# A change to a kernel

A Trainium2 kernel in raw Bass. Each change is traced through the code before it is run; then its result is given, and at the end why.

## The inputs

From the reference program:

~~~python
kernel_name = 'mk_xattn_seq_d1_seqx_r2_13e2b8'
_drawn_inputs = setup_inputs
def setup_inputs(seed: int=0):
    np.random.seed(seed)
    _w = jnp.asarray
    def _rec_inputs():
        import jax
        import jax.numpy as jnp
        _rk = jax.random.key(seed)
        x = -0.0002928 + 1 * jax.random.normal(jax.random.fold_in(_rk, 1), (8, 1024, 512), jnp.float32)
        _lenS = 1024 - jax.random.randint(jax.random.fold_in(_rk, 7), (8,), 0, max(1, 1024 // 4) + 1, jnp.int32)
        _lenS2 = 64 - jax.random.randint(jax.random.fold_in(_rk, 8), (8,), 0, max(1, 64 // 4) + 1, jnp.int32)
        _ctx_1024P = jax.random.normal(jax.random.fold_in(_rk, 11), (8, 16, 512), jnp.float32)
        _ctx_1024c = jax.random.dirichlet(jax.random.fold_in(_rk, 511), 0.3 * jnp.ones((16,), jnp.float32), (8, 64))
        _ctx_1024t = jnp.einsum('bsk,bkd->bsd', _ctx_1024c, _ctx_1024P)
        _ctx_1024t = _ctx_1024t * jax.lax.rsqrt(jnp.mean(jnp.square(_ctx_1024t)) + 1e-12) * 0.953939
        ctx_1024 = -1.39393e-06 + 0.999914 * (_ctx_1024t + 0.3 * jax.random.normal(jax.random.fold_in(_rk, 611), (8, 64, 512), jnp.float32))
        return (x, ctx_1024)
    x, ctx_1024 = _rec_inputs()
    def _L0_xattn_setup():
        import jax, jax.numpy as jnp
        import numpy as np
        D_MODEL = 512
        NUM_HEADS = 16
        D_K = D_MODEL // NUM_HEADS
        LN_EPS = 1e-05
        key = jax.random.key(seed)
        ks = jax.random.split(key, 9)
        B, S = (2, 1024)
        scale = 1.0 / np.sqrt(D_MODEL)
        return {'query': jax.random.normal(ks[0], (B, S, D_MODEL), jnp.float32), 'key': jax.random.normal(ks[1], (B, S, D_MODEL), jnp.float32), 'value': jax.random.normal(ks[2], (B, S, D_MODEL), jnp.float32), 'w_q': jax.random.normal(ks[3], (D_MODEL, D_MODEL), jnp.float32) * scale, 'w_k': jax.random.normal(ks[4], (D_MODEL, D_MODEL), jnp.float32) * scale, 'w_v': jax.random.normal(ks[5], (D_MODEL, D_MODEL), jnp.float32) * scale, 'w_o': jax.random.normal(ks[6], (D_MODEL, D_MODEL), jnp.float32) * scale, 'b_o': jnp.zeros((D_MODEL,), jnp.float32), 'ln_gamma': jnp.ones((D_MODEL,), jnp.float32), 'ln_beta': jnp.zeros((D_MODEL,), jnp.float32)}
    _L0_xattn_all = _L0_xattn_setup()
    _L0_xattn_in = {k: v for k, v in _L0_xattn_all.items() if k in ('w_q', 'w_k', 'w_v', 'w_o', 'b_o', 'ln_gamma', 'ln_beta')}
    del _L0_xattn_all
    return {'x': x, 'ctx_1024': ctx_1024, 'L0_xattn_w_q': _L0_xattn_in['w_q'], 'L0_xattn_w_k': _L0_xattn_in['w_k'], 'L0_xattn_w_v': _L0_xattn_in['w_v'], 'L0_xattn_w_o': _L0_xattn_in['w_o'], 'L0_xattn_b_o': _L0_xattn_in['b_o'], 'L0_xattn_ln_gamma': _L0_xattn_in['ln_gamma'], 'L0_xattn_ln_beta': _L0_xattn_in['ln_beta']}
def setup_inputs(seed=0):
    import zlib
    import numpy as np
    out = dict(_drawn_inputs(seed))
    spreads = {'L0_xattn_b_o': (0.0, 0.1),
     'L0_xattn_ln_gamma': (1.0, 0.2),
     'L0_xattn_ln_beta': (0.0, 0.1)}
    factors = {}
    for name, (base, spread) in spreads.items():
        noise = np.random.default_rng([zlib.crc32(name.encode()), seed]).standard_normal(out[name].shape)
        drawn = base * np.exp(spread * noise) if base else spread * noise
        out[name] = jnp.asarray(drawn.astype(out[name].dtype))
    for name, factor in factors.items():
        out[name] = (out[name] * factor).astype(out[name].dtype)
    return out
~~~

## The kernel

This version passes the check below. Parts that the changes do not touch are left out, as marked.

~~~python
from contextlib import ExitStack
import concourse.bass as bass
from concourse import mybir
def cross_attention_kernel(nc, xT, x, ctxT, wqT, wkT, wvT, woT, b_o, gamma, beta, out):
    fp32, fp32r = mybir.dt.float32, mybir.dt.float32r
    ALU, ACT, AX = mybir.AluOpType, mybir.ActivationFunctionType, mybir.AxisListType
    P = 128
    DM, ROWS = xT.shape
    CTX_ROWS = ctxT.shape[1]
    BATCHES, HEADS = 8, 16
    KEYS = CTX_ROWS // BATCHES
    DK = DM // HEADS
    KT = DM // P
    CHUNK = 512
    CHUNKS = ROWS // CHUNK
    G = KT
    SLOTS = CHUNKS * G
    TILES = ROWS // P
# ... lines 19 to 24 stand in the diff
    assert CHUNKS == 2 * BATCHES and 2 * KEYS == P and KT * P == DM and TILES == SLOTS and DK == 32
    def wait(eng, sem, value):
        if value > 0:
            eng.wait_ge(sem, value)
    xT_v = xT.rearrange("(k p) n -> k p n", p=P)
    ctxT_v, wqT_v, wkT_v, wvT_v, woT_v = (
        a.rearrange("(k p) n -> k p n", p=P) for a in (ctxT, wqT, wkT, wvT, woT))
    with ExitStack() as ctx:
        def sb(name, shape, dt, stack=ctx):
            return stack.enter_context(nc.sbuf_tensor(name, shape, dt))
        def sem(name):
            return ctx.enter_context(nc.semaphore(name))
        def tiled(names, dt, stack=ctx):
# ... lines 38 to 45 stand in the diff
        kbd_hi, kbd_lo = sb("kbd_hi", [P, 2, G, P], fp32r), sb("kbd_lo", [P, 2, G, P], fp32r)
        gamma_row, beta_row, bias_row = (sb(n, [P, DM], fp32) for n in ("gamma_row", "beta_row", "bias_row"))
        signs = sb("signs", [P, 2, KEYS], fp32)
        select = sb("select", [P, P], fp32r)
# ... lines 50 to 66 stand in the diff
            wk_lo, wk_hi, ctx_lo, ctx_hi = tiled(("wk_lo", "wk_hi", "ctx_lo", "ctx_hi"), fp32r, first)
        c_hi, c_lo = [None, None], [None, None]
        for odd in range(2):
            c_hi[odd] = sb(f"c_hi{odd}", [P, G, CHUNK], fp32r)
            c_lo[odd] = sb(f"c_lo{odd}", [P, G, CHUNK], fp32r)
        def ps(name, banks):
            return ctx.enter_context(nc.psum_tensor(name, [P, banks, 512], fp32))
        ps_s, ps_c, ps_q, ps_o = ps("ps_s", 4), ps("ps_c", 2), ps("ps_q", 1), ps("ps_o", 1)
        def out_bank(i):
            return (ps_q if i >= TILES - OUT_LAG and i % 2 else ps_o)[:, 0, :]
        ctx_loaded, wk_loaded, wv_loaded, wq_loaded, wo_loaded = (
# ... lines 78 to 84 stand in the diff
        select_filled = sem("select_filled")
        first_keys_hi_done, first_keys_lo_done = sem("first_keys_hi_done"), sem("first_keys_lo_done")
        keys_product, keys_hi_done, keys_lo_done = sem("keys_product"), sem("keys_hi_done"), sem("keys_lo_done")
        values_product, even_values_done, odd_values_done = (
            sem("values_product"), sem("even_values_done"), sem("odd_values_done"))
        kbd_filled = [sem(f"kbd_filled{s}") for s in range(2)]
        ctx_hi_done, wk_hi_done, wq_hi_done, wv_hi_done, wo_hi_done = (
            sem(f"{n}_hi_done") for n in ("ctx", "wk", "wq", "wv", "wo"))
        ctx_lo_done, wk_lo_done, wq_lo_done, wv_lo_done, wo_lo_done = (
            sem(f"{n}_lo_done") for n in ("ctx", "wk", "wq", "wv", "wo"))
        x_hi_done, x_lo_done = sem("x_hi_done"), sem("x_lo_done")
        q_product, q_hi_done, q_lo_done = sem("q_product"), sem("q_hi_done"), sem("q_lo_done")
        scores_done, turned_done, half_max_done = sem("scores_done"), sem("turned_done"), sem("half_max_done")
        upper_max_done, row_max_done, max_hi_done = sem("upper_max_done"), sem("row_max_done"), sem("max_hi_done")
        max_lo_done, max_turned_done, max_rows_filled = (
            sem("max_lo_done"), sem("max_turned_done"), sem("max_rows_filled"))
        first_halves_done = sem("first_halves_done")
        shifted_done, exp_done = sem("shifted_done"), sem("exp_done")
        c_product, log_sum_done, inverse_done, c_raw_done = (
            sem(n) for n in ("c_product", "log_sum_done", "inverse_done", "c_raw_done"))
        c_hi_done, c_lo_done = sem("c_hi_done"), sem("c_lo_done")
        o_product, z_done, stats_done, mean_var_done = (
            sem(n) for n in ("o_product", "z_done", "stats_done", "mean_var_done"))
        log_var_done, rstd_done, shift_done, normed_done, scaled_done, y_done = (
            sem(n) for n in ("log_var_done", "rstd_done", "shift_done", "normed_done", "scaled_done", "y_done"))
        last_scaled_done, last_y_done = sem("last_scaled_done"), sem("last_y_done")
# ... lines 111 to 121 left out
        def _(sp):
# ... lines 123 to 136 left out
            sp.wait_ge(consts_done, 1)
            for pair in range(2):
                for part in range(2):
                    for head in range(2):
                        row = 64 * pair + 8 * part + 4 * head + pair
                        sp.dma_start(select[row:row + 1, KEYS * head:KEYS * (head + 1)].bitcast(fp32),
                                     signs[0:1, part, :]).then_inc(select_filled, 16)
            for u in range(KT, SPLIT_AHEAD + 3):
                sp.wait_ge(x_lo_done, u - KT + 1)
# ... lines 146 to 194 stand in the diff
        def _(pe):
            def three_passes(dst, pairs, first=True, last=True):
                passes = [p for (l_hi, l_lo), (r_hi, r_lo) in pairs
                          for p in ((l_lo, r_hi), (l_hi, r_lo), (l_hi, r_hi))]
                for n, (lhs, rhs) in enumerate(passes):
                    mm = nc.tensor.matmul(dst, lhs, rhs, start=(first and n == 0),
                                          stop=(last and n == len(passes) - 1))
                return mm
# ... lines 203 to 205 left out
            for k in range(KT):
                pe.wait_ge(ctx_lo_done, k + 1)
                pe.wait_ge(wk_lo_done, k + 1)
                for g in range(G):
                    dims = slice(g * P, (g + 1) * P)
                    mm = three_passes(ps_s[:, g, :], [((wk_hi[:, k, dims], wk_lo[:, k, dims]),
                                                       (ctx_hi[:, k, :], ctx_lo[:, k, :]))],
                                      first=(k == 0), last=(k == KT - 1))
                    if k == KT - 1:
                        mm.then_inc(keys_product, 1)
            def project_queries(n):
                c, g = divmod(n, G)
                wait(pe, q_lo_done, n)
                if g == 0 and c > 0:
                    pe.wait_ge(x_lo_done, KT * (c + 1))
                for k in range(KT):
                    if n == 0:
                        pe.wait_ge(x_lo_done, k + 1)
                        pe.wait_ge(wq_lo_done, k + 1)
                    mm = three_passes(ps_q[:, 0, :], [
                        ((wq_hi[:, k, g * P:(g + 1) * P], wq_lo[:, k, g * P:(g + 1) * P]),
                         (x_hi[:, c % 2, k, :], x_lo[:, c % 2, k, :]))], first=(k == 0), last=(k == KT - 1))
                mm.then_inc(q_product, 1)
            def project_values(b2):
# ... lines 230 to 232 left out
                for k in range(KT):
                    if b2 == 0:
                        pe.wait_ge(wv_lo_done, k + 1)
                    mm = three_passes(ps_o[:, 0, :], [((ctx_hi[:, k, keys], ctx_lo[:, k, keys]),
                                                       (wv_hi[:, k, :], wv_lo[:, k, :]))],
                                      first=(k == 0), last=(k == KT - 1))
                mm.then_inc(values_product, 1)
            def score(n):
                b, g, s = n // PER_BATCH, n % G, n % 2
                wait(pe, q_lo_done, n + 1)
# ... lines 243 to 245 left out
                elif n % PER_BATCH == 0:
                    pe.wait_ge(kbd_filled[b % 2], 16 * 8 * ((b + 1) // 2))
                wait(pe, exp_done, n - 1)
# ... lines 249 to 255 stand in the diff
                if n == 0:
                    pe.wait_ge(select_filled, 16 * 8)
                pe.wait_ge(max_rows_filled, 64 * (n + 1))
                for pair in range(2):
                    rows = slice(64 * pair, 64 * (pair + 1))
                    mm = nc.tensor.matmul(ps_s[:, 2 * (n % 2) + pair, :], select[rows, :], max_rows[rows, :],
                                          start=False, stop=True, skip_group_check=True)
                mm.then_inc(shifted_done, 1)
            def combine_values(n):
                b, g = n // PER_BATCH, n % G
                pe.wait_ge(exp_done, n + 1)
                wait(pe, c_raw_done, n)
# ... lines 268 to 271 left out
                for what in range(2):
                    for pair in range(2):
                        for head in range(2):
                            rows, col = slice(64 * head, 64 * (head + 1)), 64 * (what ^ head) + 32 * pair
                            mm = nc.tensor.matmul(ps_c[col:col + DK, head, :],
# ... lines 277 to 283 stand in the diff
                elif i < TILES - OUT_LAG:
                    pe.wait_ge(z_done, i)
# ... lines 286 to 298 stand in the diff
                lower, upper = slice(0, 64), slice(64, 128)
                dims, tile = slice(g * P, (g + 1) * P), slice(t * P, (t + 1) * P)
                w, x_ = (wq_hi, wq_lo), (x_hi, x_lo)
                cx, wo = (c_hi[oc % 2], c_lo[oc % 2]), (wo_hi, wo_lo)
                def query(half, k, step):
                    l, r = ((1, 0), (0, 1), (0, 0))[step]
                    return nc.tensor.matmul(ps_q[:, 0, :], w[l][half, k, dims], x_[r][half, qc % 2, k, :],
# ... lines 306 to 312 left out
                if not second:
# ... lines 314 to 319 left out
                    for k in range(KT):
# ... lines 321 to 324 left out
                        for step in range(3):
                            query(lower, k, step)
                            mm = output(upper, k, step)
                    mm.then_inc(first_halves_done, 1)
                else:
                    pe.wait_ge(first_halves_done, i + 1)
                    for k in range(KT):
                        for step in range(3):
                            mm_q, mm_o = query(upper, k, step), output(lower, k, step)
                            if k == KT - 1 and step == 2:
# ... lines 335 to 368 stand in the diff
            nc.scalar.preload_act_table_set("natural_log_exp_and_others")
            def to_hi(dst, src):
                return nc.scalar.activation(dst, src, ACT.Copy)
            def split_hi(hi, raw, k, loaded, done, value=16):
                act.wait_ge(loaded[k], value)
                to_hi(hi[:, k, :], raw[:, k, :]).then_inc(done, 1)
            def split_x(u):
                c, k = divmod(u, KT)
                act.wait_ge(xT_loaded[k], 16 * (c + 1))
                if k == 0:
                    wait(act, q_product, KT * (c - 1))
                to_hi(x_hi[:, c % 2, k, :], xT_raw[:, k, :]).then_inc(x_hi_done, 1)
            def even_values(b2):
                act.wait_ge(values_product, b2 + 1)
                for head in range(2):
# ... lines 384 to 392 stand in the diff
                nc.scalar.activation(max_hl[:, 1, :], max_hl[:, 0, :].bitcast(fp32), ACT.Identity, scale=-1.0
                                     ).then_inc(max_hi_done, 1)
            def log_sums(n):
                act.wait_ge(c_product, n + 1)
                wait(act, c_raw_done, n)
                nc.scalar.activation(inverse[0:64, :], ps_c[64:128, 0, :], ACT.Ln)
                nc.scalar.activation(inverse[64:128, :], ps_c[0:64, 1, :], ACT.Ln).then_inc(log_sum_done, 1)
            def invert_sums(n):
                act.wait_ge(log_sum_done, n + 1)
                nc.scalar.activation(inverse[:, :], inverse[:, :], ACT.Exp, scale=-1.0).then_inc(inverse_done, 1)
            def context_to_hi(n):
                c, g = divmod(n, G)
                if n == 0:
                    act.wait_ge(keys_product, G)
                if n == G:
                    act.wait_ge(values_product, KT)
                if g == 0:
                    wait(act, o_product, G * (c - 1))
# ... lines 411 to 429 stand in the diff
                wait(act, c_product, n - 1)
                nc.scalar.activation(probs[:, n % 2, :, :], ps_s[:, 2 * (n % 2):2 * (n % 2) + 2, :], ACT.Exp,
                                     scale=SCALE).then_inc(exp_done, 1)
# ... lines 433 to 435 left out
            for k in range(KT):
                split_hi(wq_hi, wq_raw, k, wq_loaded, wq_hi_done)
            for u in range(KT):
                split_x(u)
            for g in range(G):
                act.wait_ge(keys_product, g + 1)
                to_hi(keys_hi[:, :, g, :], ps_s[:, g, :].rearrange("p (b k) -> p b k", k=KEYS)).then_inc(keys_hi_done, 1)
            act.wait_ge(keys_zeroed, 2)
            act.wait_ge(keys_hi_done, G)
            for j in range(4):
                to_hi(key_blocks(kbd_hi, 0, j), keys_hi[DK * j:DK * (j + 1), 0, :, :].bitcast(fp32)
                      ).then_inc(first_keys_hi_done, 1)
            queries_to_hi(0)
# ... lines 449 to 456 stand in the diff
                split_x(t + SPLIT_AHEAD)
# ... lines 458 to 513 stand in the diff
                return nc.vector.tensor_tensor(dst, whole, hi.bitcast(fp32), ALU.subtract)
            def split_lo(raw, hi, lo, k, hi_done, lo_done):
                dve.wait_ge(hi_done, k + 1)
                to_lo(lo[:, k, :], raw[:, k, :], hi[:, k, :]).then_inc(lo_done, 1)
            def odd_values(b2):
                dve.wait_ge(values_product, b2 + 1)
                for head in range(2):
                    nc.vector.tensor_copy(values[64 * head:64 * (head + 1), 2 * b2 + 1, :, :, :],
# ... lines 522 to 528 stand in the diff
                split_lo(ctx_raw, ctx_hi, ctx_lo, k, ctx_hi_done, ctx_lo_done)
                split_lo(wk_raw, wk_hi, wk_lo, k, wk_hi_done, wk_lo_done)
            for k in range(KT):
                split_lo(wq_raw, wq_hi, wq_lo, k, wq_hi_done, wq_lo_done)
            for k in range(KT):
                dve.wait_ge(x_hi_done, k + 1)
                to_lo(x_lo[:, 0, k, :], xT_raw[:, k, :], x_hi[:, 0, k, :]).then_inc(x_lo_done, 1)
# ... lines 536 to 544 left out
            def turn_scores(n):
                s = n % 2
                dve.wait_ge(scores_done, n + 1)
                nc.vector.transpose(turned[:, :], ps_s[:, 2 * s:2 * s + 2, :].rearrange("p b r -> p (b r)")
                                    ).then_inc(turned_done, 1)
            def half_maxima(n):
                dve.wait_ge(turned_done, n + 1)
                nc.vector.tensor_reduce(half_max[:, 0, :], turned[:, :].rearrange("p (b i) -> p b i", i=32),
                                        axis=AX.X, op=ALU.max).then_inc(half_max_done, 1)
            def fold_halves(n):
                dve.wait_ge(half_max_done, n + 1)
                if n == 0:
                    dve.wait_ge(consts_done, 1)
                for first in (0, 64):
                    nc.vector.tensor_reduce(half_max[first:first + 32, 1, :],
                                            half_max[first + 32:first + 64, 0, :].unsqueeze(2),
                                            axis=AX.X, op=ALU.max).then_inc(upper_max_done, 1)
                dve.wait_ge(upper_max_done, 2 * (n + 1))
                wait(dve, max_hi_done, n)
                nc.vector.tensor_reduce(max_hl[:, 0, :].bitcast(fp32), half_max[:, :, :].rearrange("p h b -> p b h"),
                                        axis=AX.X, op=ALU.max).then_inc(row_max_done, 1)
            def turn_max(n):
                dve.wait_ge(max_hi_done, n + 1)
                nc.vector.tensor_reduce(max_hl[:, 2, :].bitcast(fp32),
                                        max_hl[:, 0:2, :].bitcast(fp32).rearrange("p h b -> p b h"),
                                        axis=AX.X, op=ALU.add).then_inc(max_lo_done, 1)
                dve.wait_ge(max_lo_done, n + 1)
                wait(dve, max_rows_filled, 64 * n)
                nc.vector.transpose(max_turned[:, :, :].rearrange("p h b -> p (h b)"),
                                    max_hl[:, 1:3, :].bitcast(fp32).rearrange("p h b -> p (h b)")
                                    ).then_inc(max_turned_done, 1)
            def divide(n):
                dve.wait_ge(inverse_done, n + 1)
                wait(dve, c_lo_done, n)
                nc.vector.tensor_tensor(c_raw[0:64, :], ps_c[0:64, 0, :], inverse[0:64, :], ALU.mult)
# ... lines 580 to 646 stand in the diff
            nc.gpsimd.memset(signs[:, 0, :], 1.0)
            nc.gpsimd.memset(signs[:, 1, :], -1.0)
            nc.gpsimd.memset(half_max[:, 1, :], 0.0)
            nc.gpsimd.memset(max_rows[:, :].bitcast(fp32), 0.0)
            nc.gpsimd.memset(select[:, :].bitcast(fp32), 0.0).then_inc(consts_done, 1)
            nc.gpsimd.memset(ones[:, :], 1.0).then_inc(ones_done, 1)
            for k in range(KT):
                pool.wait_ge(wv_loaded[k], 16)
                nc.gpsimd.tensor_copy(wv_hi[:, k, :], wv_raw[:, k, :]).then_inc(wv_hi_done, 1)
# ... lines 656 to 658 left out
            def split_x(u):
                c, k = divmod(u, KT)
                pool.wait_ge(x_hi_done, u + 1)
                if u == KT:
                    pool.wait_ge(x_lo_done, KT)
                nc.gpsimd.tensor_tensor(x_lo[:, c % 2, k, :], xT_raw[:, k, :],
                                        x_hi[:, c % 2, k, :].bitcast(fp32), ALU.subtract).then_inc(x_lo_done, 1)
            def context_to_lo(n):
                c, g = divmod(n, G)
                pool.wait_ge(c_hi_done, n + 1)
                nc.gpsimd.tensor_tensor(c_lo[c % 2][:, g, :], c_raw[:, :], c_hi[c % 2][:, g, :].bitcast(fp32),
                                        ALU.subtract).then_inc(c_lo_done, 1)
# ... lines 671 to 683 stand in the diff
                s = i % 4
                if i == 0:
                    pool.wait_ge(gains_loaded, 32)
                pool.wait_ge(normed_done, i + 1)
                nc.gpsimd.tensor_tensor(y[:, s, :], y[:, s, :], gamma_row[:, :], ALU.mult).then_inc(scaled_done, 1)
                pool.wait_ge(scaled_done, i + 1)
                nc.gpsimd.tensor_tensor(y[:, s, :], y[:, s, :], beta_row[:, :], ALU.add).then_inc(y_done, 1)
            for u in range(KT, SPLIT_AHEAD):
                split_x(u)
            for t in range(OUT_LAG):
                split_x(t + SPLIT_AHEAD)
                if 3 <= t < 3 + KT:
                    k = t - 3
# ... lines 697 to 739 stand in the diff
    import concourse.bacc as bacc
    from concourse.bass_utils import run_bass_kernel_spmd
    x = np.asarray(x)
    rows = x.reshape(-1, x.shape[-1])
    ctx_rows = np.asarray(ctx_1024).reshape(-1, x.shape[-1])
    arrays = {"xT": rows.T, "x": rows, "ctxT": ctx_rows.T,
# ... lines 746 to 757 left out
~~~

## The check

Each version is built for the chip and then run in the instruction-level simulator with its race detector on. The run must end, and the outputs must be finite and agree with the reference within bounds. A version can fail by a data race, a semaphore race, a deadlock, NaN or inf, wrong values, a read of memory that it has not written, or a refusal by the build. The simulator fills memory that was never written with NaN and refuses most reads of bytes that still belong to an earlier tile.

## Change 1, to the kernel above

~~~diff
--- before.py
+++ after.py
@@ -19,6 +19,7 @@
     PER_BATCH = SLOTS // BATCHES
     OUT_LAG = 7
     SPLIT_AHEAD = 5
+    BY_DVE = 2
     WARM = 10
     SCALE = float(DK) ** -0.5
     EPS = 1e-5
@@ -38,8 +39,11 @@
             return [sb(name, [P, KT, DM], dt, stack) for name in names]
         with ExitStack() as raw:
             wq_raw, wo_raw, wv_raw = tiled(("wq_raw", "wo_raw", "wv_raw"), fp32, raw)
-        wq_lo, wo_lo, wv_lo = tiled(("wq_lo", "wo_lo", "wv_lo"), fp32r)
-        wq_hi, wo_hi, wv_hi = tiled(("wq_hi", "wo_hi", "wv_hi"), fp32r)
+        wq_lo, wo_lo = tiled(("wq_lo", "wo_lo"), fp32r)
+        with ExitStack() as first:
+            wv_lo, wv_hi = tiled(("wv_lo", "wv_hi"), fp32r, first)
+        z, y = (sb(n, [P, 4, DM], fp32) for n in ("z", "y"))
+        wq_hi, wo_hi = tiled(("wq_hi", "wo_hi"), fp32r)
         keys_hi, keys_lo = (sb(n, [P, BATCHES, G, KEYS], fp32r) for n in ("keys_hi", "keys_lo"))
         values = sb("values", [P, BATCHES, G, 2, DK], fp32)
         ones = sb("ones", [P, DK], fp32)
@@ -50,17 +54,17 @@
         eps_column = sb("eps_column", [P, 1], fp32)
         xT_raw = sb("xT_raw", [P, KT, CHUNK], fp32)
         x_hi, x_lo = sb("x_hi", [P, 2, KT, CHUNK], fp32r), sb("x_lo", [P, 2, KT, CHUNK], fp32r)
-        q_hi, q_lo = sb("q_hi", [P, CHUNK], fp32r), sb("q_lo", [P, CHUNK], fp32r)
+        q_hi, q_lo = sb("q_hi", [P, 2, CHUNK], fp32r), sb("q_lo", [P, 2, CHUNK], fp32r)
         turned = sb("turned", [P, 2 * CHUNK], fp32)
         half_max = sb("half_max", [P, 2, 32], fp32)
         max_hl, max_turned = sb("max_hl", [P, 3, 32], fp32r), sb("max_turned", [P, 2, 32], fp32)
         max_rows = sb("max_rows", [P, CHUNK], fp32r)
         probs = sb("probs", [P, 2, 2, CHUNK], fp32)
         inverse, c_raw = sb("inverse", [P, CHUNK], fp32), sb("c_raw", [P, CHUNK], fp32)
-        x_raw, z, y = sb("x_raw", [P, 2, DM], fp32), sb("z", [P, 2, DM], fp32), sb("y", [P, 4, DM], fp32)
-        stats = sb("stats", [P, 2, 6], fp32)
-        mean_var = sb("mean_var", [P, 2, 2], fp32)
-        log_var, rstd, shift = (sb(n, [P, 2], fp32) for n in ("log_var", "rstd", "shift"))
+        x_raw = sb("x_raw", [P, 4, DM], fp32)
+        stats = sb("stats", [P, 4, 6], fp32)
+        mean_var = sb("mean_var", [P, 4, 2], fp32)
+        log_var, rstd, shift = (sb(n, [P, 4], fp32) for n in ("log_var", "rstd", "shift"))
         with ExitStack() as raw:
             wk_raw, _, ctx_raw = tiled(("wk_raw", "wk_hi_place", "ctx_raw"), fp32, raw)
         with ExitStack() as first:
@@ -78,7 +82,7 @@
             [sem(f"{n}_loaded{k}") for k in range(KT)] for n in ("ctx", "wk", "wv", "wq", "wo"))
         bias_loaded, gains_loaded = sem("bias_loaded"), sem("gains_loaded")
         xT_loaded = [sem(f"xT_loaded{k}") for k in range(KT)]
-        x_loaded = [sem(f"x_loaded{s}") for s in range(2)]
+        x_loaded = [sem(f"x_loaded{s}") for s in range(4)]
         x_biased = sem("x_biased")
         y_stored = [sem(f"y_stored{s}") for s in range(4)]
         keys_zeroed, consts_done, ones_done = sem("keys_zeroed"), sem("consts_done"), sem("ones_done")
@@ -146,49 +150,64 @@
                 load_xT(u)
             sp.wait_ge(keys_zeroed, 2)
             sp.wait_ge(keys_lo_done, G)
-            def late_loads(t):
-                if 1 <= t <= KT:
-                    for head in range(2):
-                        sp.dma_start(wo_raw[64 * head:64 * (head + 1), t - 1, :],
-                                     woT_v[t - 1, :, :].rearrange("(p h d) n -> h p d n", p=2, h=2)[head, :, :, :]
-                                     ).then_inc(wo_loaded[t - 1], 16)
-                if t == 5:
-                    sp.dma_start(bias_row[:, :], b_o.partition_broadcast(P)).then_inc(bias_loaded, 16)
-                    for s in range(2):
-                        sp.dma_start(x_raw[:, s, :], x[s * P:(s + 1) * P, :]).then_inc(x_loaded[s], 16)
-                    for row, src in ((gamma_row, gamma), (beta_row, beta)):
-                        sp.dma_start(row[:, :], src.partition_broadcast(P)).then_inc(gains_loaded, 16)
-            for t in range(SLOTS + OUT_LAG + 2):
-                i = t - OUT_LAG + 1
-                if 2 <= i < TILES:
-                    sp.wait_ge(z_done, i - 1)
-                    sp.dma_start(x_raw[:, i % 2, :], x[P * i:P * (i + 1), :]).then_inc(x_loaded[i % 2], 16)
+            def load_x(i):
+                wait(sp, z_done, i - 3)
+                sp.dma_start(x_raw[:, i % 4, :], x[P * i:P * (i + 1), :]).then_inc(x_loaded[i % 4], 16)
+            def fill_max_rows(n):
+                sp.wait_ge(max_turned_done, n + 1)
+                wait(sp, shifted_done, n)
+                for pair in range(2):
+                    for part in range(2):
+                        row = 64 * pair + 8 * part
+                        sp.dma_start(max_rows[row:row + 8, :].bitcast(fp32).rearrange("p (b j) -> p b j", j=32),
+                                     max_turned[:, part, :]).then_inc(max_rows_filled, 16)
+            def load_ahead(t):
                 u = t + SPLIT_AHEAD + 3
                 if u < SLOTS:
                     sp.wait_ge(x_lo_done, u - KT + 1)
                     load_xT(u)
-                if t < SLOTS:
-                    sp.wait_ge(max_turned_done, t + 1)
-                    wait(sp, shifted_done, t)
-                    for pair in range(2):
-                        for part in range(2):
-                            row = 64 * pair + 8 * part
-                            sp.dma_start(max_rows[row:row + 8, :].bitcast(fp32).rearrange("p (b j) -> p b j", j=32),
-                                         max_turned[:, part, :]).then_inc(max_rows_filled, 16)
-                i = t - OUT_LAG - 2
-                if i >= 0:
-                    if i == TILES - 1:
-                        sp.wait_ge(last_y_done, 1)
-                    else:
-                        sp.wait_ge(y_done, i + 1)
-                    sp.dma_start(out[P * i:P * (i + 1), :], y[:, i % 4, :]).then_inc(y_stored[i % 4], 16)
-                late_loads(t)
+            def next_keys(t):
                 b, r = t // PER_BATCH + 1, t % PER_BATCH
                 if b < BATCHES and r < 4:
                     if r == 0:
                         wait(sp, scores_done, t)
                     for f in (2 * r, 2 * r + 1):
                         fill_keys(sp, b, f // 4, f % 4)
+            def store(i):
+                if i >= TILES - BY_DVE:
+                    sp.wait_ge(last_y_done, i - (TILES - BY_DVE) + 1)
+                else:
+                    sp.wait_ge(y_done, i + 1)
+                sp.dma_start(out[P * i:P * (i + 1), :], y[:, i % 4, :]).then_inc(y_stored[i % 4], 16)
+            for t in range(OUT_LAG):
+                fill_max_rows(t)
+                load_ahead(t)
+                if 1 <= t <= KT:
+                    for head in range(2):
+                        sp.dma_start(wo_raw[64 * head:64 * (head + 1), t - 1, :],
+                                     woT_v[t - 1, :, :].rearrange("(p h d) n -> h p d n", p=2, h=2)[head, :, :, :]
+                                     ).then_inc(wo_loaded[t - 1], 16)
+                if t == 1:
+                    sp.dma_start(bias_row[:, :], b_o.partition_broadcast(P)).then_inc(bias_loaded, 16)
+                if t in (2, 3):
+                    load_x(2 * t - 4)
+                    load_x(2 * t - 3)
+                if t == 5:
+                    for row, src in ((gamma_row, gamma), (beta_row, beta)):
+                        sp.dma_start(row[:, :], src.partition_broadcast(P)).then_inc(gains_loaded, 16)
+                next_keys(t)
+            load_ahead(OUT_LAG)
+            for t in range(OUT_LAG + 1, SLOTS + 1):
+                load_x(t - 4)
+                load_ahead(t)
+                if t >= OUT_LAG + 2:
+                    store(t - OUT_LAG - 2)
+                fill_max_rows(t - 1)
+                next_keys(t)
+            for i in range(SLOTS - OUT_LAG - 1, TILES):
+                if i + 5 < TILES:
+                    load_x(i + 5)
+                store(i)
             for s in range(4):
                 sp.wait_ge(y_stored[s], 16 * TILES // 4)
         @block.tensor
@@ -249,7 +268,7 @@
                 for step, (lhs, rhs) in enumerate(((kbd_lo, q_hi), (kbd_hi, q_lo), (kbd_hi, q_hi))):
                     for pair in range(2):
                         rows = slice(64 * pair, 64 * (pair + 1))
-                        mm = nc.tensor.matmul(ps_s[:, 2 * s + pair, :], lhs[rows, b % 2, g, :], rhs[rows, :],
+                        mm = nc.tensor.matmul(ps_s[:, 2 * s + pair, :], lhs[rows, b % 2, g, :], rhs[rows, s, :],
                                               start=(step == 0), stop=(step == 2))
                 mm.then_inc(scores_done, 1)
             def subtract_max(n):
@@ -277,7 +296,7 @@
                                                   ones[rows, :] if what else values[rows, b, g, pair, :],
                                                   probs[rows, n % 2, pair, :], start=True, stop=True)
                 mm.then_inc(c_product, 1)
-            def project_output(i):
+            def project_output(i, ks=range(KT)):
                 c, t = divmod(i, G)
                 if i == TILES - OUT_LAG:
                     pe.wait_ge(q_lo_done, SLOTS)
@@ -286,13 +305,13 @@
                 else:
                     pe.wait_ge(z_done, i - 1)
                 rows = slice(t * P, (t + 1) * P)
-                for k in range(KT):
-                    if t == 0:
-                        pe.wait_ge(c_lo_done, G * c + k + 1)
+                for k in ks:
+                    pe.wait_ge(c_lo_done, G * c + k + 1)
                     mm = three_passes(out_bank(i), [((c_hi[c % 2][:, k, rows], c_lo[c % 2][:, k, rows]),
                                                      (wo_hi[:, k, :], wo_lo[:, k, :]))],
                                       first=(k == 0), last=(k == KT - 1))
-                mm.then_inc(o_product, 1)
+                if k == KT - 1:
+                    mm.then_inc(o_product, 1)
             def project_both(n, i, second):
                 qc, g = divmod(n, G)
                 oc, t = divmod(i, G)
@@ -335,34 +354,37 @@
                                 mm_q.then_inc(q_product, 1)
                                 mm_o.then_inc(o_product, 1)
             project_queries(0)
-            for t in range(SLOTS - 1):
-                n, i = t + 1, t - OUT_LAG
-                if i >= 0:
-                    project_both(n, i, False)
-                    score(t)
-                    project_both(n, i, True)
-                    combine_values(t - 2)
-                    subtract_max(t - 1)
-                    continue
+            for t in range(OUT_LAG):
                 score(t)
-                project_queries(n)
-                if t >= 1:
+                project_queries(t + 1)
+                if 1 <= t < OUT_LAG - 1:
                     subtract_max(t - 1)
                 if 1 <= t <= KT:
                     project_values(t - 1)
                 if t >= 2:
                     combine_values(t - 2)
+            for t in range(OUT_LAG, SLOTS - 1):
+                project_both(t + 1, t - OUT_LAG, False)
+                subtract_max(t - 2)
+                project_both(t + 1, t - OUT_LAG, True)
+                score(t)
+                combine_values(t - 2)
+            subtract_max(SLOTS - 3)
+            project_output(56)
             score(SLOTS - 1)
-            project_output(56)
             combine_values(SLOTS - 3)
+            project_output(57)
             subtract_max(SLOTS - 2)
-            project_output(57)
             project_output(58)
+            combine_values(SLOTS - 2)
             subtract_max(SLOTS - 1)
-            combine_values(SLOTS - 2)
             project_output(59)
             combine_values(SLOTS - 1)
-            for i in (60, 61, 62, 63):
+            for i in (60, 61):
+                project_output(i, range(KT - 1))
+            for i in (60, 61):
+                project_output(i, (KT - 1,))
+            for i in (62, 63):
                 project_output(i)
         @block.scalar
         def _(act):
@@ -384,9 +406,9 @@
                     to_hi(values[64 * head:64 * (head + 1), 2 * b2, :, :, :], projected_values(0, head)
                           ).then_inc(even_values_done, 1)
             def queries_to_hi(n):
-                wait(act, scores_done, n)
+                wait(act, scores_done, n - 1)
                 act.wait_ge(q_product, n + 1)
-                to_hi(q_hi[:, :], ps_q[:, 0, :]).then_inc(q_hi_done, 1)
+                to_hi(q_hi[:, n % 2, :], ps_q[:, 0, :]).then_inc(q_hi_done, 1)
             def negate_max(n):
                 act.wait_ge(row_max_done, n + 1)
                 wait(act, max_turned_done, n)
@@ -411,19 +433,19 @@
                 act.wait_ge(c_raw_done, n + 1)
                 to_hi(c_hi[c % 2][:, g, :], c_raw[:, :]).then_inc(c_hi_done, 1)
             def invert_deviation(i):
-                s = i % 2
+                s = i % 4
                 act.wait_ge(mean_var_done, i + 1)
-                wait(act, shift_done, i - 1)
+                wait(act, normed_done, min(i - 3, TILES - BY_DVE))
                 nc.scalar.activation(log_var[:, s:s + 1], mean_var[:, s, 1:2], ACT.Ln, bias=eps_column[:, :]
                                      ).then_inc(log_var_done, 1)
                 act.wait_ge(log_var_done, i + 1)
                 nc.scalar.activation(rstd[:, s:s + 1], log_var[:, s:s + 1], ACT.Exp, scale=-0.5
                                      ).then_inc(rstd_done, 1)
             def normalise(i):
-                s = i % 2
+                s = i % 4
                 act.wait_ge(shift_done, i + 1)
-                wait(act, y_stored[i % 4], 16 * (i // 4))
-                nc.scalar.activation(y[:, i % 4, :], z[:, s, :], ACT.Identity, bias=shift[:, s:s + 1],
+                wait(act, y_stored[s], 16 * (i // 4))
+                nc.scalar.activation(y[:, s, :], z[:, s, :], ACT.Identity, bias=shift[:, s:s + 1],
                                      scale=rstd[:, s:s + 1]).then_inc(normed_done, 1)
             def exponentiate(n):
                 act.wait_ge(shifted_done, n + 1)
@@ -449,8 +471,6 @@
             for u in range(KT, SPLIT_AHEAD):
                 split_x(u)
             for t in range(OUT_LAG):
-                if t >= 1:
-                    negate_max(t - 1)
                 if t >= 3:
                     log_sums(t - 3)
                     invert_sums(t - 3)
@@ -458,56 +478,59 @@
                 if 3 <= t < 3 + KT:
                     split_hi(wo_hi, wo_raw, t - 3, wo_loaded, wo_hi_done, 32)
                 queries_to_hi(t + 1)
-                if t >= 1:
+                negate_max(t)
+                if 1 <= t < OUT_LAG - 1:
                     exponentiate(t - 1)
+                if 1 <= t <= KT:
+                    even_values(t - 1)
                 if t >= 3:
                     context_to_hi(t - 3)
-                if 1 <= t <= KT:
-                    even_values(t - 1)
             for t in range(OUT_LAG, SLOTS - 1):
                 i = t - OUT_LAG - 1
+                if i >= 1:
+                    normalise(i - 1)
                 log_sums(t - 3)
-                negate_max(t - 1)
                 invert_sums(t - 3)
+                if t + SPLIT_AHEAD < SLOTS:
+                    split_x(t + SPLIT_AHEAD)
+                exponentiate(t - 2)
+                if i >= 0:
+                    negate_max(t - 1)
+                context_to_hi(t - 3)
                 if i >= 0:
                     invert_deviation(i)
-                if t + SPLIT_AHEAD < SLOTS:
-                    split_x(t + SPLIT_AHEAD)
-                context_to_hi(t - 3)
-                if i >= 0:
-                    normalise(i)
                 queries_to_hi(t + 1)
-                exponentiate(t - 1)
+            normalise(54)
             log_sums(SLOTS - 4)
+            invert_sums(SLOTS - 4)
+            exponentiate(SLOTS - 3)
+            context_to_hi(SLOTS - 4)
             negate_max(SLOTS - 2)
-            invert_sums(SLOTS - 4)
             invert_deviation(55)
-            context_to_hi(SLOTS - 4)
-            normalise(55)
             log_sums(SLOTS - 3)
             invert_sums(SLOTS - 3)
+            normalise(55)
             exponentiate(SLOTS - 2)
             negate_max(SLOTS - 1)
             context_to_hi(SLOTS - 3)
             invert_deviation(56)
             exponentiate(SLOTS - 1)
+            log_sums(SLOTS - 2)
+            invert_sums(SLOTS - 2)
             normalise(56)
             invert_deviation(57)
-            log_sums(SLOTS - 2)
-            invert_sums(SLOTS - 2)
+            context_to_hi(SLOTS - 2)
             normalise(57)
-            invert_deviation(58)
-            context_to_hi(SLOTS - 2)
-            normalise(58)
             log_sums(SLOTS - 1)
             invert_sums(SLOTS - 1)
-            invert_deviation(59)
+            invert_deviation(58)
             context_to_hi(SLOTS - 1)
-            normalise(59)
-            for i in (60, 61, 62):
+            normalise(58)
+            for i in (59, 60, 61):
                 invert_deviation(i)
                 normalise(i)
-            invert_deviation(63)
+            for i in (62, 63):
+                invert_deviation(i)
         @block.vector
         def _(dve):
             def to_lo(dst, whole, hi):
@@ -522,7 +545,7 @@
                                           projected_values(1, head)).then_inc(odd_values_done, 1)
             def queries_to_lo(n):
                 dve.wait_ge(q_hi_done, n + 1)
-                to_lo(q_lo[:, :], ps_q[:, 0, :], q_hi[:, :]).then_inc(q_lo_done, 1)
+                to_lo(q_lo[:, n % 2, :], ps_q[:, 0, :], q_hi[:, n % 2, :]).then_inc(q_lo_done, 1)
             for t in (kbd_hi, kbd_lo):
                 nc.vector.memset(t[:, :, :, :].bitcast(fp32), 0.0).then_inc(keys_zeroed, 1)
             for k in range(KT):
@@ -580,67 +603,78 @@
                 nc.vector.tensor_tensor(c_raw[64:128, :], ps_c[64:128, 1, :], inverse[64:128, :], ALU.mult
                                         ).then_inc(c_raw_done, 1)
             def add_residual(i):
-                s = i % 2
+                s = i % 4
                 dve.wait_ge(o_product, i + 1)
                 dve.wait_ge(x_biased, i + 1)
-                wait(dve, normed_done, i - 1)
+                wait(dve, normed_done, i - 3)
                 nc.vector.tensor_tensor(z[:, s, :], out_bank(i), x_raw[:, s, :], ALU.add).then_inc(z_done, 1)
             def statistics(i):
                 dve.wait_ge(z_done, i + 1)
-                nc.vector.bn_stats(stats[:, i % 2, :], z[:, i % 2, :]).then_inc(stats_done, 1)
+                nc.vector.bn_stats(stats[:, i % 4, :], z[:, i % 4, :]).then_inc(stats_done, 1)
                 dve.wait_ge(stats_done, i + 1)
-                wait(dve, shift_done, i - 1)
-                nc.vector.bn_aggr(mean_var[:, i % 2, :], stats[:, i % 2, :]).then_inc(mean_var_done, 1)
+                wait(dve, shift_done, i - 3)
+                nc.vector.bn_aggr(mean_var[:, i % 4, :], stats[:, i % 4, :]).then_inc(mean_var_done, 1)
+            def finish(i):
+                s = i % 4
+                dve.wait_ge(mean_var_done, i + 1)
+                wait(dve, y_stored[s], 16 * (i // 4))
+                nc.vector.scalar_tensor_tensor(out=y[:, s, :], in0=z[:, s, :], scalar=mean_var[:, s, 0:1],
+                                               in1=gamma_row[:, :], op0=ALU.subtract, op1=ALU.mult
+                                               ).then_inc(last_scaled_done, 1)
+                dve.wait_ge(rstd_done, i + 1)
+                dve.wait_ge(last_scaled_done, i - (TILES - BY_DVE) + 1)
+                nc.vector.scalar_tensor_tensor(out=y[:, s, :], in0=y[:, s, :], scalar=rstd[:, s:s + 1],
+                                               in1=beta_row[:, :], op0=ALU.mult, op1=ALU.add).then_inc(last_y_done, 1)
             for t in range(OUT_LAG):
-                if t >= 1:
-                    turn_max(t - 1)
                 turn_scores(t)
                 half_maxima(t)
                 fold_halves(t)
+                queries_to_lo(t + 1)
+                turn_max(t)
                 if t >= 3:
                     divide(t - 3)
-                queries_to_lo(t + 1)
                 if 1 <= t <= KT:
                     odd_values(t - 1)
             for t in range(OUT_LAG, SLOTS - 1):
                 i = t - OUT_LAG
-                turn_max(t - 1)
+                if i >= 1:
+                    turn_scores(t - 1)
+                    half_maxima(t - 1)
                 divide(t - 3)
-                turn_scores(t)
-                half_maxima(t)
+                if i >= 1:
+                    fold_halves(t - 1)
+                    statistics(i - 1)
+                    turn_max(t - 1)
                 add_residual(i)
                 queries_to_lo(t + 1)
-                fold_halves(t)
-                statistics(i)
+            turn_scores(SLOTS - 2)
+            half_maxima(SLOTS - 2)
+            divide(SLOTS - 4)
+            fold_halves(SLOTS - 2)
+            statistics(55)
             turn_max(SLOTS - 2)
-            divide(SLOTS - 4)
+            add_residual(56)
             turn_scores(SLOTS - 1)
-            add_residual(56)
             half_maxima(SLOTS - 1)
             fold_halves(SLOTS - 1)
+            add_residual(57)
             turn_max(SLOTS - 1)
             divide(SLOTS - 3)
             statistics(56)
-            for i in (57, 58):
-                add_residual(i)
-                statistics(i)
+            add_residual(58)
+            statistics(57)
             divide(SLOTS - 2)
+            statistics(58)
             add_residual(59)
             statistics(59)
             divide(SLOTS - 1)
-            for i in (60, 61, 62, 63):
+            for i in (60, 61):
                 add_residual(i)
                 statistics(i)
-            i, s = TILES - 1, (TILES - 1) % 2
-            dve.wait_ge(mean_var_done, i + 1)
-            wait(dve, y_stored[i % 4], 16 * (i // 4))
-            nc.vector.scalar_tensor_tensor(out=y[:, i % 4, :], in0=z[:, s, :], scalar=mean_var[:, s, 0:1],
-                                           in1=gamma_row[:, :], op0=ALU.subtract, op1=ALU.mult
-                                           ).then_inc(last_scaled_done, 1)
-            dve.wait_ge(rstd_done, i + 1)
-            dve.wait_ge(last_scaled_done, 1)
-            nc.vector.scalar_tensor_tensor(out=y[:, i % 4, :], in0=y[:, i % 4, :], scalar=rstd[:, s:s + 1],
-                                           in1=beta_row[:, :], op0=ALU.mult, op1=ALU.add).then_inc(last_y_done, 1)
+            for i in (62, 63):
+                add_residual(i)
+                statistics(i)
+                finish(i)
         @block.gpsimd
         def _(pool):
             nc.gpsimd.memset(eps_column[:, :], EPS)
@@ -671,13 +705,13 @@
             def add_bias(i):
                 if i == 0:
                     pool.wait_ge(bias_loaded, 16)
-                pool.wait_ge(x_loaded[i % 2], 16 * (i // 2 + 1))
-                nc.gpsimd.tensor_tensor(x_raw[:, i % 2, :], x_raw[:, i % 2, :], bias_row[:, :], ALU.add
+                pool.wait_ge(x_loaded[i % 4], 16 * (i // 4 + 1))
+                nc.gpsimd.tensor_tensor(x_raw[:, i % 4, :], x_raw[:, i % 4, :], bias_row[:, :], ALU.add
                                         ).then_inc(x_biased, 1)
             def shift_mean(i):
-                s = i % 2
+                s = i % 4
                 pool.wait_ge(rstd_done, i + 1)
-                wait(pool, normed_done, i - 1)
+                wait(pool, normed_done, i - 3)
                 nc.gpsimd.tensor_scalar(shift[:, s:s + 1], mean_var[:, s, 0:1], rstd[:, s:s + 1], -1.0,
                                         ALU.mult, ALU.mult).then_inc(shift_done, 1)
             def scale(i):
@@ -697,43 +731,43 @@
                     pool.wait_ge(wo_hi_done, k + 1)
                     nc.gpsimd.tensor_tensor(wo_lo[:, k, :], wo_raw[:, k, :],
                                             wo_hi[:, k, :].bitcast(fp32), ALU.subtract).then_inc(wo_lo_done, 1)
+                if t >= 5:
+                    add_bias(t - 5)
                 if t >= 3:
                     context_to_lo(t - 3)
-            add_bias(0)
             for t in range(OUT_LAG, SLOTS - 1):
-                i = t - OUT_LAG
+                i = t - OUT_LAG - 1
                 if i >= 1:
-                    shift_mean(i - 1)
+                    scale(i - 1)
                 if t + SPLIT_AHEAD < SLOTS:
                     split_x(t + SPLIT_AHEAD)
+                add_bias(i + 3)
                 context_to_lo(t - 3)
-                if i >= 1:
-                    scale(i - 1)
-                add_bias(i + 1)
+                if i >= 0:
+                    shift_mean(i)
+            scale(54)
+            add_bias(57)
+            add_bias(58)
+            context_to_lo(SLOTS - 4)
             shift_mean(55)
-            context_to_lo(SLOTS - 4)
+            add_bias(59)
             scale(55)
-            add_bias(57)
+            add_bias(60)
             context_to_lo(SLOTS - 3)
             shift_mean(56)
+            add_bias(61)
             scale(56)
-            add_bias(58)
             shift_mean(57)
+            context_to_lo(SLOTS - 2)
+            add_bias(62)
             scale(57)
-            add_bias(59)
             shift_mean(58)
-            context_to_lo(SLOTS - 2)
+            context_to_lo(SLOTS - 1)
+            add_bias(63)
             scale(58)
-            add_bias(60)
-            shift_mean(59)
-            context_to_lo(SLOTS - 1)
-            scale(59)
-            add_bias(61)
-            for i in (60, 61, 62):
+            for i in (59, 60, 61):
                 shift_mean(i)
                 scale(i)
-                if i < 62:
-                    add_bias(i + 2)
 def kernel(x, ctx_1024, L0_xattn_w_q, L0_xattn_w_k, L0_xattn_w_v, L0_xattn_w_o, L0_xattn_b_o,
            L0_xattn_ln_gamma, L0_xattn_ln_beta):
     import numpy as np
~~~

### Trace

1. The hunks in order.
 - Constants: `BY_DVE = 2`.
 - SBUF: `wv_lo`, `wv_hi` go into a closed `first` stack; `z`, `y` `[P, 4, DM]` follow it.
 - SBUF: `q_hi`, `q_lo` gain two slots; `x_raw`, `stats`, `mean_var`, `log_var`, `rstd`, `shift` go to four.
 - Semaphores: `x_loaded` becomes four.
 - SP: helpers `load_x`, `fill_max_rows`, `load_ahead`, `next_keys`, `store`; new prologue, loop and tail.
 - PE: `score` reads `rhs[rows, s, :]`; `project_output` takes `ks`; `subtract_max(t - 2)` precedes `score(t)`; tiles 60 and 61 are split.
 - ACT: slots of 4 and a new order, with `normalise` one trip later.
 - DVE: slots of 4, `finish` for tiles 62 and 63, maxima of slot t-1 in trip t.
 - Pool: `add_bias`, `shift_mean` by 4; new order in prologue, loop and tail.

2. Does any new placement overlap live bytes? The raw stack puts `wv_raw` at bytes 16-24 KiB of the group. `wv_lo` lies over it, and `wv_hi` at 24-32 KiB. After that stack closes, `z` (4*512*4 = 8 KiB) takes the `wv_lo` place and `y` the `wv_hi` place. `z` is first written by `add_residual(0)`, after `dve.wait_ge(o_product, i + 1)`. PE issues `project_values(0..3)` at t=1..4, before output 0, and the Trainium skill's TensorE page says matmuls complete in program order. `y` is written later still, behind `shift_done`. That closes. Space shrinks: `z` and `y` give up 12 KiB of their own, while `x_raw` and the `q` pair add 8 KiB.

3. Two q slots: `queries_to_hi(n)` waits `scores_done` at n-1, which means `score(n-2)`, the last reader of slot n%2, is complete. `queries_to_lo(n)` follows `q_hi_done` n+1, so it inherits that order. `score(n)` waits `q_lo_done` n+1. Closed.

4. Does subtracting later deadlock? PE subtracts 0..4 in the prologue (t=1..5), 5..60 in the loop (t=7..62), then 61, 62, 63. ACT exponentiates 0..4, 5..60, 61, 62, 63. SP fills rows 0..6, then 7..63 at t=8..64. The lists match.
 At t=7, `subtract_max(5)` needs fill 5, already in the SP prologue. `exponentiate(5)` then frees the banks for `score(7)`, which waits `exp_done` 6.
 At t=30, `subtract_max(28)` needs fill 28, made in SP trip 29 after `turn_max(28)` of DVE trip 29. That needs `negate_max(28)` in ACT trip 29, placed after `exponentiate(27)`, whose subtraction is in PE trip 29. Each dependency points to an earlier trip or an earlier link, so there is no cycle.

5. Maxima buffers: `turned` is rewritten only after `fold_halves` waited `half_max_done`. `max_hl[:, 0, :]` is guarded by `wait(dve, max_hi_done, n)`, `max_turned` by `max_rows_filled` 64n, and `max_rows` by `shifted_done` n. The new order keeps one `turn_max(n)` before `turn_scores(n+1)`. Closed.

6. Residual inputs: `load_x(i)` waits `z_done` i-3, the sum of tile i-4 in the same slot. SP loads 0..3 in the prologue, 4..60 at t=8..64, then 61, 62, 63 at i=56, 57, 58. Each tile is loaded once. `store` covers 0..55 in the loop and 56..63 after it. Closed.

7. Is the bias added once to each tile? The lines are `if t >= 5: add_bias(t - 5)` in a prologue of seven trips, which gives tiles 0 and 1. The loop has `i = t - OUT_LAG - 1` and `add_bias(i + 3)`: t=7 gives i=-1, tile 2; t=30 gives i=22, tile 25; the last trip is t=62, since the range ends at SLOTS-1=63, giving i=54, tile 57. The tail then reads `scale(54)`, `add_bias(57)`, `add_bias(58)`, followed by 59, 60, 61, 62, 63.
 The total is 2+56+7 = 65 calls for 64 tiles, and tile 57 occurs twice. SLOTS = CHUNKS*G = 16*4 = 64 by the assert, so the count stands.

8. What stops the second `add_bias(57)`? Its wait is `x_loaded[1]` at 16*(57//4+1) = 240, already met, so it runs. It reads and writes `x_raw[:, 1, :]` and increments `x_biased` to 59.
 `add_residual(57)` reads that slot after `dve.wait_ge(x_biased, i + 1)`, that is 58, a value the first call already supplies.

9. Might another chain order `add_residual(57)` after the second call? Its `o_product` 58 needs `project_output(57)`, and so `combine_values(61)` and `c_lo_done` 60. `context_to_lo(59)` supplies the 60th in Pool trip 62, before the tail. `normed_done` 54 is older.
 DVE earlier passes `fold_halves(63)`, needing `negate_max(62)`, which in ACT follows `normalise(54)`. That needs `shift_mean(54)`, also in Pool trip 62. PE earlier passes `subtract_max(61)`, needing SP's fill 61, behind `store(53)` and so `scale(53)`. `scale(54)` and whatever follows it in Pool appear in none of these chains. So Pool's second write of slot 1 and DVE's read of it are unordered.

10. Further effects of the surplus count: `add_residual(58)` waits `x_biased` 59, which the second call for tile 57 meets before `add_bias(58)` has run. `add_residual(58)` reads `x_raw[:, 2, :]`, which `add_bias(58)` writes, so that pair has lost its semaphore too. The later tiles are one count early as well. `load_x(61)` waits only `z_done` 58, so the DMA into slot 1 has no order against the second call either. If the duplicate lands before the DVE read, tile 57 gets the bias twice, and `b_o` is drawn with spread 0.1, so the values are off as well.

11. Remaining places. `finish(62)` and `finish(63)` wait `mean_var_done`, `y_stored`, `rstd_done` and their own `last_scaled_done` counts 1 and 2; `store` uses 1 and 2. ACT normalises up to 61, and `min(i - 3, TILES - BY_DVE)` stays reachable (at most 60). For outputs 60 and 61 the banks are `ps_o` and `ps_q`, with `z_done` 59 and 60 releasing them. `c_lo_done` 64 is awaited for k=3, and `context_to_lo(63)` needs `combine_values(63)`, issued before them. These close. Lines 306-324 of `project_both` are left out; nothing in the finding rests on them.

12. The fault is the repeated `add_bias(57)` after a loop that already ends with tile 57. Unordered accesses to `x_raw` slots 1 and 2 follow from the printed waits on any schedule, and the double bias follows only if the write precedes the read. No hang or earlier fault appeared. The forecast is a data race found by the detector, with wrong values as the next possibility.

Verdict before the run: it fails with a data race (chance of passing: 4 in 100).

### Result

The version failed with a data race.

~~~text
RaceCondition: Single-core race (core 0)
READ(x_raw) without proper synchronization with prior op WRITE(x_raw) which is Pool instruction #368, but this READ is only synchronized with Pool instructions through #365.
Prior Instruction I-10177 :  PL TensorTensor wait:S[x_loaded1]>=240 out=[dt.float32@x_raw_set+512:[[2048, 128], [1, 512]]] in=[dt.float32@x_raw_set+512:[[2048, 128], [1, 512]], dt.float32@bias_row_set:[[512, 128], [1, 512]]] op=AluOpType.add  update:S[x_biased]++1
Current Instruction I-9309 : DVE TensorTensor wait:S[normed_done]>=54 out=[dt.float32@z_set+512:[[2048, 128], [1, 512]]] in=[dt.float32@ps_q_set:[[512, 128], [1, 512]], dt.float32@x_raw_set+512:[[2048, 128], [1, 512]]] op=AluOpType.add  update:S[z_done]++1
~~~

## Trying a fix

Steps 7 to 9 found this fault. Pool #368 is the tail's `add_bias(57)`, with `x_loaded1` at 240; the DVE line is `add_residual(57)`, reading slot 1. Its cover through #365 fits `shift_mean(54)`, as #366 and #367 are the two operations of `scale(54)`. The repair drops the tail call.

~~~diff
--- before.py
+++ after.py
@@ -747,5 +747,4 @@
                     shift_mean(i)
             scale(54)
-            add_bias(57)
             add_bias(58)
             context_to_lo(SLOTS - 4)
~~~

With 2 + 56 + 6 calls, `add_bias` runs once for each tile, so `x_biased` i+1 again means tile i, and `load_x(61)` meets no stray write to slot 1. The other tail lists were recounted and each tile or slot occurs once. The fewer increments starve no wait: `add_residual(63)` needs exactly 64. The loads for tiles 58 to 63 wait on earlier sums and stores, so no cycle appears. A second hidden race in the reordered code, or in left-out lines, is the remaining risk. Chance of passing: 88 in 100.

The patched version passed the check.

The pass confirms that the repeated call was the only fault the check meets in this version; the patched version was not run on a chip. The patch cures the fault: it removes a stray in-place update, adds no wait, and gives up no overlap and no part of the change. The printed helper lists show no second repeated or missing tile, so nothing else has to be mended.

## Why change 1 failed

The rule, from the code and the message, is that a counting wait covers only the increments up to its value; a surplus call of the same helper lies beyond it. Before the change, the loop's `add_bias(i + 1)` ended at tile 56 and the tail began at 57, so each count stood for its own tile.

A chip can be harmed too (not run): the Trainium skill's overview says the engines run in parallel, ordered only by semaphores.

The trace in hindsight. The forecast of the trace was right. Step 7 decided it by counting the calls at the loop's last trip and the tail, and step 9 by showing that no other chain orders the read. Two side claims are false. Step 10 is right that `x_biased` no longer guards slot 2, but step 12 is wrong to call the slot's accesses unordered: `divide(61)`, which DVE issues before `add_residual(58)`, waits `c_lo_done` 61, so `context_to_lo(60)` and the earlier `add_bias(58)` in Pool are done. Step 10 also finds no order between `load_x(61)` and the second call; but SP first passes `store(55)`, which waits `y_done` 56 from `scale(55)`, and that follows the second call in Pool. Step 10's surplus count itself is real and is gone in the patched version, though for the later tiles other waits order the reads as well. The patched version differs by that one line, so the doubts closed in steps 2 to 6 and 11, on placement, q slots, order of subtraction and the last tiles, are settled for the simulator, including the left-out lines of `project_both`; for the chip a pass settles nothing.

To carry over. When a software pipeline is shifted and its calls are split among prologue, loop and tail, list the tile numbers of each helper at the loop's last trip and the tail's first call: a repeated in-place update also puts every later counting wait one ahead.
